# Interleaving per-block layer-norm statistics, final output and the last table store with the closing message tiles of both graph layers

A Trainium2 kernel in raw Bass, reviewed for correctness before it was run.

## The reference

~~~python
import numpy as np
import jax
import jax.numpy as jnp
def _softmax(x, axis=-1):
    return jax.nn.softmax(x, axis=axis)
def _gelu(x):
    return jax.nn.gelu(x, approximate=True)
def _silu(x):
    return jax.nn.silu(x)
def _sigmoid(x):
    return jax.nn.sigmoid(x)
def _layernorm(x, axis=-1, eps=1e-05):
    m = jnp.mean(x, axis=axis, keepdims=True)
    v = jnp.var(x, axis=axis, keepdims=True)
    return (x - m) / jnp.sqrt(v + eps)
def _scatter_add(tgt, idx, src, axis=0):
    return tgt.at[idx].add(src)
def _segment_sum(src, seg, n):
    return jax.ops.segment_sum(src, seg, n)
kernel_name = 'mk_gnn_preln_d2_gnn_r32_4285ae'
def setup_inputs(seed: int=0):
    np.random.seed(seed)
    _w = jnp.asarray
    def _rec_inputs():
        import jax
        import jax.numpy as jnp
        _gk = jax.random.key(seed)
        x = -0.0002117 + 1 * jax.random.normal(jax.random.fold_in(_gk, 1), (3125, 256), jnp.float32)
        src = jax.random.randint(jax.random.fold_in(_gk, 2), (50000,), 0, 3125, jnp.int32)
        dst = jnp.minimum((3125 * jax.random.uniform(jax.random.fold_in(_gk, 3), (50000,)) ** 2.0).astype(jnp.int32), 99999)
        _o = jnp.argsort(dst, stable=True)
        src = src[_o]
        dst = dst[_o]
        edge_type_8 = jax.random.randint(jax.random.fold_in(_gk, 13), (50000,), 0, 8, jnp.int32)
        edge_weight = jax.random.uniform(jax.random.fold_in(_gk, 14), (50000,), jnp.float32, 0.0, 1)
        return (x, src, dst, edge_type_8, edge_weight)
    x, src, dst, edge_type_8, edge_weight = _rec_inputs()
    def _L0_gnn_setup():
        import jax, jax.numpy as jnp
        import numpy as np
        N_NODES = 3125
        N_EDGES = 100000
        D_IN = 256
        D_OUT = 256
        key = jax.random.key(seed)
        k1, k2, k3, k4, k5, k6 = jax.random.split(key, 6)
        x = jax.random.normal(k1, (N_NODES, D_IN), dtype=jnp.float32)
        edge_src = jax.random.randint(k2, (N_EDGES,), 0, N_NODES, dtype=jnp.int32)
        edge_dst = jax.random.randint(k3, (N_EDGES,), 0, N_NODES, dtype=jnp.int32)
        edge_weight = jax.random.uniform(k4, (N_EDGES,), dtype=jnp.float32)
        weight = jax.random.normal(k5, (D_IN, D_OUT), dtype=jnp.float32) * 0.02
        bias = jax.random.uniform(k6, (D_OUT,), dtype=jnp.float32)
        return {'x': x, 'edge_src': edge_src, 'edge_dst': edge_dst, 'edge_weight': edge_weight, 'weight': weight, 'bias': bias}
    _L0_gnn_all = _L0_gnn_setup()
    _L0_gnn_in = {k: v for k, v in _L0_gnn_all.items() if k in ('weight', 'bias')}
    del _L0_gnn_all
    def _L1_gnn_setup():
        import jax, jax.numpy as jnp
        import numpy as np
        N_NODES = 50000
        N_EDGES = 25000
        D_IN = 256
        D_OUT = 256
        N_REL = 8
        key = jax.random.key(seed)
        k_x, k_ei, k_et, k_w = jax.random.split(key, 4)
        x = jax.random.normal(k_x, (N_NODES, D_IN), dtype=jnp.float32)
        edge_index = jax.random.randint(k_ei, (2, N_EDGES), 0, N_NODES, dtype=jnp.int32)
        edge_type = jax.random.randint(k_et, (N_EDGES,), 0, N_REL, dtype=jnp.int32)
        limit = float(np.sqrt(6.0 / (D_IN + D_OUT)))
        weight = jax.random.uniform(k_w, (N_REL, D_IN, D_OUT), dtype=jnp.float32, minval=-limit, maxval=limit)
        bias = jnp.zeros((D_OUT,), dtype=jnp.float32)
        return {'x': x, 'edge_index': edge_index, 'edge_type': edge_type, 'weight': weight, 'bias': bias}
    _L1_gnn_all = _L1_gnn_setup()
    _L1_gnn_in = {k: v for k, v in _L1_gnn_all.items() if k in ('weight', 'bias')}
    del _L1_gnn_all
    return {'x': x, 'src': src, 'dst': dst, 'edge_type_8': edge_type_8, 'edge_weight': edge_weight, 'L0_gnn_weight': _L0_gnn_in['weight'], 'L0_gnn_bias': _L0_gnn_in['bias'], 'L1_gnn_weight': _L1_gnn_in['weight'], 'L1_gnn_bias': _L1_gnn_in['bias']}
def reference(x, src, dst, edge_type_8, edge_weight, L0_gnn_weight, L0_gnn_bias, L1_gnn_weight, L1_gnn_bias):
    import jax
    import jax.numpy as jnp
    def _L0_gnn_ref(x, edge_src, edge_dst, edge_weight, weight, bias):
        import jax, jax.numpy as jnp
        import numpy as np
        N_NODES = 3125
        N_EDGES = 100000
        D_IN = 256
        D_OUT = 256
        support = x @ weight
        msgs = support[edge_src] * edge_weight[:, None]
        out = jax.ops.segment_sum(msgs, edge_dst, num_segments=N_NODES)
        return out + bias
    def _L1_gnn_ref(x, edge_index, edge_type, weight, bias):
        import jax, jax.numpy as jnp
        import numpy as np
        N_NODES = 50000
        N_EDGES = 25000
        D_IN = 256
        D_OUT = 256
        N_REL = 8
        num_nodes = x.shape[0]
        row, col = (edge_index[0], edge_index[1])
        xt = jnp.einsum('ni,rio->rno', x, weight)
        messages = xt[edge_type, col]
        out = jax.ops.segment_sum(messages, row, num_segments=num_nodes)
        return jax.nn.relu(out + bias)
    edge_index = jnp.stack([src, dst])
    h = jnp.maximum(_layernorm(x, axis=-1), 0.0)
    x = x + _L0_gnn_ref(h, src, dst, edge_weight, L0_gnn_weight, L0_gnn_bias)
    h = jnp.maximum(_layernorm(x, axis=-1), 0.0)
    x = x + _L1_gnn_ref(h, edge_index, edge_type_8, L1_gnn_weight, L1_gnn_bias)
    return x
_drawn_inputs = setup_inputs
def setup_inputs(seed=0):
    import zlib
    import numpy as np
    out = dict(_drawn_inputs(seed))
    spreads = {'L1_gnn_bias': (0.0, 0.466)}
    factors = {}
    for name, (base, spread) in spreads.items():
        noise = np.random.default_rng([zlib.crc32(name.encode()), seed]).standard_normal(out[name].shape)
        drawn = base * np.exp(spread * noise) if base else spread * noise
        out[name] = jnp.asarray(drawn.astype(out[name].dtype))
    for name, factor in factors.items():
        out[name] = (out[name] * factor).astype(out[name].dtype)
    return out
~~~

## The kernel before

This version passed the check below.

Parts that the change does not touch are left out, as marked.

~~~python
import concourse.bass as bass
from concourse import mybir
from contextlib import ExitStack
def gnn_kernel(nc, x, src, dst, etype, ew, w0, b0, w1, b1, out):
    f32, i32 = mybir.dt.float32, mybir.dt.int32
    bf16, f16, f32r = mybir.dt.bfloat16, mybir.dt.float16, mybir.dt.float32r
    ALU = mybir.AluOpType
    ACT = mybir.ActivationFunctionType
    AX = mybir.AxisListType
    ds = bass.ds
    P = 128
    N, D = x.shape
    E = src.shape[0]
    R = w1.shape[0]
    KC = D // P
    NB = -(-N // P)
    NFULL = N // P
    NREST = N - NFULL * P
    NP = NB * P
    EP = 125
    EC = E // EP
    T = -(-E // P) + NB
    U = 16
    AHEAD = 8
    TI = T // U
    CI = EC // U
    assert EP * EC == E and TI * U == T and CI * U == EC and CI == NB and TI == CI + 1
    TU = 5
    assert NB % TU == 0 and D == KC * P and P == 128
    SR = 8
    G = 4
    U0 = 2 * G
    STEPS0 = NB + 1
    EC0 = STEPS0 * U0
    SCAT0 = (EC - EC0) // U0
    EC1 = 19 * U
    HALF = NB // 2 + 1
    SCAT1 = (EC - EC1) // U0
    assert (SCAT0 + STEPS0) * U0 == EC and SCAT1 * U0 + EC1 == EC
    LAG = 4
    FR = 2
    RF = 4
    NSF = (5, 2)
    EPS = 1e-5
    KEY_LOW = 16
    table0 = nc.dram_tensor("table0", [NP, D], f32, kind="Internal").ap()
    table1 = nc.dram_tensor("table1", [R * NP, D], f32, kind="Internal").ap()
    tables = (table0, table1)
    scattered = [nc.dram_tensor(f"scattered{i}", [P * T, 2 - i], f32, kind="Internal").ap() for i in range(2)]
    ctx = ExitStack()
    with ctx:
        def sb(name, shape, dt=f32):
            return ctx.enter_context(nc.sbuf_tensor(name, shape, dt))
# ... lines 54 to 59 left out
        def sem(name):
            return ctx.enter_context(nc.semaphore(name))
# ... lines 62 to 141 left out
        bank = [ctx.enter_context(nc.psum_tensor(f"bank{i}", [P, 512], f32)) for i in range(8)]
        TB = (0, 1, 6, 7)
# ... lines 144 to 149 left out
        RANK = bank[7]
        def message_bank(u):
            return bank[2 + u // 2 % 4][:, u % 2 * D:(u % 2 + 1) * D]
        RING = 8
# ... lines 154 to 216 left out
        def _(sp):
            def edges(a):
                return a.rearrange("(p c) -> p c", p=EP)
            sp.dma_start(dst_i[:, :], edges(dst)).then_inc(s_dst, 16)
            sp.dma_start(src_i[:, :], edges(src)).then_inc(s_edges, 16)
            sp.dma_start(type_i[:, :], edges(etype)).then_inc(s_edges, 16)
            sp.dma_start(ew_f[:, :], edges(ew)).then_inc(s_edges, 16)
            sp.wait_ge(s_zero, 1)
            for i in range(2):
                parts = 4 >> i
                sp.dma_start(scattered[i].rearrange("(p a t) k -> p a (t k)", p=P, a=parts),
                             zeros16[:, :].bitcast(f32).rearrange("p (a t) -> p a t", a=1)
                             .broadcast_to([P, parts, T // 2])).then_inc(s_zeroed, 16)
            sp.wait_ge(s_const, 2)
            sp.dma_start(x_sb[0:NREST, NFULL, :], x[NFULL * P:N, :]).then_inc(s_x, 16)
            sp.dma_start(x_sb[:, 0:NFULL, :],
                         x[0:NFULL * P, :].rearrange("(b p) d -> p b d", p=P)).then_inc(s_x, 16)
            sp.dma_start(w0_sb[:, :, :], w0.rearrange("(k p) d -> p k d", p=P)).then_inc(s_w, 16)
            sp.dma_start(bias0[:, :], b0.partition_broadcast(P)).then_inc(s_bias, 16)
            sp.dma_start(bias1[:, :], b1.partition_broadcast(P)).then_inc(s_bias, 16)
            with sp.Fori(0, NB) as b:
                sp.wait_ge(s_staged[0], b + 1)
                sp.dma_start(table0[ds(b * P, P), :], stage0).then_inc(s_stored0, 16)
            for u in range(U0):
                sp.wait_ge(s_scat[u], 16 * SCAT0)
            sp.dma_start(back, scattered[0].rearrange("(p t) k -> p t k", p=P)).then_inc(s_back[0], 16)
            sp.wait_ge(s_place, 1)
            for k in range(KC):
                sp.dma_start(w1_sb[:, k, :, :],
                             w1[:, k * P:(k + 1) * P, :].rearrange("r p d -> p r d")).then_inc(s_w, 16)
            table1_rows = table1.rearrange("(r n) d -> n r d", r=R)
            with sp.Fori(0, NB // TU) as i:
                for u in range(TU):
                    sp.wait_ge(s_bankfree[1], i * (TU * G1) + (u + 1) * G1)
                    sp.dma_start(table1_rows[ds(i * (TU * P) + u * P, P), :, :],
                                 stage1[:, u, :, :]).then_inc(s_stored1[u], 16)
            for g in range(NB // TU):
                sp.wait_ge(s_final, g + 1)
                full = min((g + 1) * TU, NFULL)
                sp.dma_start(out[g * TU * P:full * P, :].rearrange("(b p) d -> p b d", p=P),
                             x1_sb[:, g * TU:full, :]).then_inc(s_out, 16)
            sp.dma_start(out[NFULL * P:N, :], x1_sb[0:NREST, NFULL, :]).then_inc(s_out, 16)
            sp.wait_ge(s_out, 16 * (NB // TU + 1))
        @block.gpsimd
        def _(pool):
            allow = dict(allow_small_or_imprecise_dtypes=True)
            nc.gpsimd.iota(iota_p[:, :], pattern=[[1, P]], base=0, channel_multiplier=0, **allow)
            nc.gpsimd.iota(iota_g16[:, :, :], pattern=[[1, P], [0, G]], base=0, channel_multiplier=0, **allow)
            nc.gpsimd.iota(iota_t16[:, :], pattern=[[1, T]], base=0, channel_multiplier=0, **allow)
            nc.gpsimd.iota(part[:, :], pattern=[[0, 1]], base=0, channel_multiplier=1, **allow)
            nc.gpsimd.memset(zeros16[:, :], 0.0).then_inc(s_zero, 1)
            nc.gpsimd.memset(eps_t[:, :], EPS)
            nc.gpsimd.memset(ones[:, :], 1.0).then_inc(s_const, 1)
            nc.gpsimd.memset(x_sb[:, NFULL, :], 0.0).then_inc(s_const, 1)
            def scatter_columns(layer, i, first):
                fields = pay if layer == 0 else pay1.rearrange("p (c k) -> p c k", k=1)
                places = place if layer == 0 else place1
                width = 2 - layer
                for u in range(U0):
                    if u % G == 0:
                        if not first:
                            for v in range(u, u + G):
                                pool.wait_ge(s_scat[v], i * 16 + layer * 16 * SCAT0)
                        nc.gpsimd.tensor_copy(pay_ring[:, u:u + G, 0:width], fields[:, ds(i * U0 + u, G), :])
                        nc.gpsimd.tensor_copy(place_ring[:, u:u + G],
                                              places[:, ds(i * U0 + u, G)]).then_inc(s_payring, 1)
                        pool.wait_ge(s_payring, i * (U0 // G) + (u // G + 1 + layer * SCAT0 * (U0 // G)))
                        pool.nop(nofuse=True)
                    pool.indirect_dma_start(
                        out=scattered[layer][:, :],
                        out_offset=bass.IndirectOffsetOnAxis(ap=place_ring[:, u:u + 1], axis=0),
                        in_=pay_ring[:, u, 0:width], in_offset=None).then_inc(s_scat[u], 16)
            pool.wait_ge(s_zeroed, 32)
            pool.wait_ge(s_pay, 1)
            scatter_columns(0, 0, True)
            with pool.Fori(1, SCAT0) as i:
                scatter_columns(0, i, False)
            for layer in range(2):
                if layer == 0:
                    pool.wait_ge(s_stored0, 16 * NB)
                else:
                    pool.wait_ge(s_pay, 2)
                    with pool.Fori(0, SCAT1) as i:
                        scatter_columns(1, i, False)
                    for u in range(U0):
                        pool.wait_ge(s_scat[u], 16 * (SCAT0 + SCAT1))
                    pool.wait_ge(s_msg, T)
                    pool.dma_start(back1, scattered[1].rearrange("(p t) k -> p (t k)", p=P)).then_inc(s_back[1], 16)
                    for u in range(TU):
                        pool.wait_ge(s_stored1[u], 16 * (NB // TU))
                with pool.Fori(0, TI) as i:
                    for u in range(U):
                        if u % RF == 0:
                            pool.wait_ge(s_idx, i * (U // RF) + (u // RF + layer * (T // RF) + 1))
                            pool.nop(nofuse=True)
                        pool.indirect_dma_start(
                            out=rows[:, u, :], out_offset=None, in_=tables[layer][:, :],
                            in_offset=bass.IndirectOffsetOnAxis(ap=idx_ring[:, u:u + 1], axis=0),
                        ).then_inc(s_gather[u], 16)
        @block.scalar
        def _(act):
            steps = [0]
# ... lines 319 to 324 left out
            def mean(b):
                nc.scalar.activation(x1_sb[:, ds(b, 1), :], x_sb[:, ds(b, 1), :], ACT.Identity, scale=-1.0 / D,
                                     accum_out=st_mean[:, ds(b, 1)]).then_inc(s_stats[0], 1)
            def deviation(b):
                nc.scalar.activation(x1_sb[:, ds(b, 1), :], x_sb[:, ds(b, 1), :], ACT.Square,
                                     bias=st_mean[:, ds(b, 1)],
                                     accum_out=st_sq[:, ds(b, 1)]).then_inc(s_stats[0], 1)
            mean(0)
            with act.Fori(1, NB) as b:
                mean(b)
            act.wait_ge(s_stats[0], NB)
            deviation(0)
            with act.Fori(1, NB) as b:
                deviation(b)
            act.wait_ge(s_stats[0], 2 * NB)
            nc.scalar.activation(st_std[:, :], st_sq[:, :], ACT.Sqrt, bias=eps_t[:, 0:1],
                                 scale=1.0 / D).then_inc(s_std[0], 1)
            act.wait_ge(s_norm[0], 1)
            def ew_fields(i, u):
                act.wait_ge(s_ohp, i * (U0 // G) + (u // G + 1))
                for v in range(u, u + G):
                    for k in range(2):
                        last = nc.scalar.activation(oh_f[3 + k][:, u // G % FR, :, v % G],
                                                    oh_p[:, u // G % FR, :, v % G], ACT.Copy,
                                                    scale=ew_part[k][:, ds(i * U0 + v, 1)])
                    last.then_inc(s_fieldready, 1)
            act.wait_ge(s_ewpart, 1)
            def table0_block(b, first):
                nc.scalar.activation(h_ring[:, 0, :], x_sb[:, ds(b, 1), :], ACT.Relu, bias=shift[:, ds(b, 1)],
                                     scale=rstd[:, ds(b, 1)]).then_inc(s_h[0], 1)
                ew_fields(b, 0)
                act.wait_ge(s_tp[0], b + 1)
# ... lines 357 to 362 left out
            table0_block(0, True)
            with act.Fori(1, NB) as b:
                table0_block(b, False)
            for u in range(0, U0, G):
                ew_fields(NB, u)
            def refill(layer, u, t):
                nc.scalar.activation(idx_ring[:, u:u + RF], idx[layer][:, ds(t, RF)], ACT.Copy).then_inc(s_idx, 1)
            def hi_fields(i, u):
                act.wait_ge(s_ohp, i * (U // G) + (u // G + 1 + EC0 // G))
                for v in range(u, u + G):
                    nc.scalar.activation(oh_f[0][:, u // G % FR, :, v % G], oh_p[:, u // G % FR, :, v % G],
                                         ACT.Copy, scale=hi[1][:, ds(i * U + v, 1)]).then_inc(s_fieldready, 1)
            def feed(layer, i, last, sort=False):
                for u in range(U):
                    if sort and u % G == 0:
                        hi_fields(i, u)
                    if layer == 0 and not (last and u + AHEAD >= U):
                        if u % AHEAD == 0:
                            act.wait_ge(s_ohm, i * (U // AHEAD) + (u // AHEAD + 2))
                        scaled((u + AHEAD) % U, i * U + (u + AHEAD))
                    if u % RF == RF - 1 and not last:
                        act.wait_ge(s_msg, i * U + (u + 1 + layer * T))
                        refill(layer, u + 1 - RF, i * U + (u + 1 - RF + U))
            def scaled(u, t):
                nc.scalar.activation(oh_m[:, u, :], oh_m[:, u, :], ACT.Copy,
                                     scale=ew_s[:, ds(t, 1)]).then_inc(s_ohw, 1)
            for layer in range(2):
                if layer == 1:
                    def norm_part(n, part):
                        act.wait_ge(s_stats[1], n)
                        nc.scalar.activation(st_std[:, part], st_sq[:, part], ACT.Sqrt, bias=eps_t[:, 0:1],
                                             scale=1.0 / D).then_inc(s_std[1], 1)
                        act.wait_ge(s_norm[1], n)
                    def hidden(u, b):
                        nc.scalar.activation(h_ring[:, u, :], x1_sb[:, ds(b, 1), :], ACT.Relu,
                                             bias=shift[:, ds(b, 1)], scale=rstd[:, ds(b, 1)]).then_inc(s_h[1], 1)
                    def high_part(i, u):
                        act.wait_ge(s_tp[1], i * TU + (u + 1))
                        nc.scalar.activation(hT_hi[:, u, :, :], transposed(u), ACT.Copy).then_inc(s_hT[1], 1)
                    norm_part(1, slice(0, TU))
                    for u in range(TU):
                        hidden(u, u)
                    for u in range(TU):
                        high_part(0, u)
                    norm_part(2, slice(TU, NB))
                    for u in range(TU):
                        hidden(u, TU + u)
                    def hidden_group(i, last):
                        for u in range(TU):
                            act.wait_ge(s_mm[1], i * (TU * G1) + (u + 1 - TU) * G1)
                            high_part(i, u)
                            if not last:
                                hidden(u, i * TU + (u + TU))
                    with act.Fori(1, NB // TU - 1) as i:
                        hidden_group(i, False)
                    hidden_group(NB // TU - 1, True)
                act.wait_ge(s_index[layer], 1)
                if layer == 1:
                    act.wait_ge(s_msg, T)
                for u in range(0, U, RF):
                    if layer == 0 and u == U - RF:
                        act.wait_ge(s_decoded[0], 1)
                    refill(layer, u, u)
                if layer == 0:
# ... lines 427 to 429 left out
                    act.wait_ge(s_x1, NB)
                    nc.scalar.activation(agg1[:, :, :], bias1[:, :].rearrange("p (b d) -> p b d", b=1)
                                         .broadcast_to([P, NB, D]), ACT.Copy).then_inc(s_agginit, 1)
                if layer == 0:
                    with act.Fori(0, EC1 // U) as i:
                        feed(0, i, False, True)
                    feed(0, EC1 // U, False)
                    act.wait_ge(s_w, 16 * (1 + KC))
                    act.wait_ge(s_sorted[1], 1)
                    act.wait_ge(s_pay, 2)
                    for k in range(KC):
                        nc.scalar.activation(w1_hi[:, k, :, :], w1_sb[:, k, :, :], ACT.Copy).then_inc(s_whi, 1)
                with act.Fori(0 if layer else EC1 // U + 1, TI - 1) as i:
                    feed(layer, i, False)
                feed(layer, TI - 1, True)
        @block.vector
        def _(dve):
            steps = [0]
            def step(ins):
                steps[0] += 1
                ins.then_inc(s_dve, 1)
                dve.wait_ge(s_dve, steps[0])
            V = nc.vector
            dve.sem_inc(s_acc, 1)
            dve.wait_ge(s_const, 1)
            V.tensor_scalar(before[:, :], iota_p[:, :], part[:, 0:1], None, ALU.is_gt)
            V.tensor_scalar(upto[:, :], iota_p[0:NB, 0:NB], part[0:NB, 0:1], None, ALU.is_ge)
            step(V.tensor_scalar(ident[:, :], iota_p[:, :], part[:, 0:1], None, ALU.is_equal))
            V.sem_inc(s_ident, 1)
            def buckets(layer):
                node = dst_i if layer == 0 else src_i
                step(V.tensor_scalar(tmp_i[:, :], node[:, :], 7, None, ALU.logical_shift_right))
                step(V.tensor_copy(bucket[:, :], tmp_i[:, :]))
            def keys(layer):
                key_hi = pos_t[layer]
                node, other = (dst_i, src_i) if layer == 0 else (src_i, dst_i)
                step(V.tensor_scalar(tmp_i[:, :], node[:, :], P - 1, None, ALU.bitwise_and))
                step(V.tensor_copy(key_lo[:, :], tmp_i[:, :]))
                if layer == 0:
# ... lines 469 to 537 left out
            def sort_tile(layer, c, u):
                V.tensor_scalar(oh_t[:, u % SR, :], iota_t16[0:EP, :], pos_t[layer][:, ds(c, 1)], None,
                                ALU.is_equal).then_inc(s_sortready, 1)
            def hold_keys(layer):
# ... lines 542 to 544 left out
                step(V.tensor_copy(part_hi, bank[0][:, 0:T]))
                step(V.scalar_tensor_tensor(key, part_hi, float(KEY_LOW * P), bank[1][:, 0:T],
                                            ALU.mult, ALU.add))
            def decode(layer):
                if layer == 0:
                    hold_keys(0)
                dec_i, dec_j = (free0[:, k * T:(k + 1) * T].bitcast(i32) for k in (0, 1))
                dec_f, dec_g = (free0[:, k * T:(k + 1) * T] for k in (2, 3))
                dve.wait_ge(s_back[layer], 16)
                if layer == 0:
                    step(V.tensor_tensor(dec_f, dec_f, back[:, :, 0], ALU.add))
                else:
                    step(V.tensor_tensor(dec_f, key_hold, back1, ALU.add))
                step(V.tensor_copy(dec_i, dec_f))
                step(V.tensor_scalar(dec_j, dec_i, 7, None, ALU.logical_shift_right))
                step(V.tensor_copy(dec_g, dec_j))
                V.tensor_scalar(idx[layer][:, :], dec_g, -float(KEY_LOW), 0.0, ALU.add,
                                ALU.max).then_inc(s_index[layer], 1)
                step(V.tensor_scalar(dec_j, dec_i, P - 1, None, ALU.bitwise_and))
                step(V.tensor_copy(local[layer][:, :], dec_j))
                step(V.tensor_scalar(dec_g, dec_f, 0.0, -2.0 * P, ALU.is_equal, ALU.mult))
                step(V.tensor_tensor(local[layer][:, :], local[layer][:, :], dec_g, ALU.add))
                if layer == 0:
                    step(V.tensor_copy(dec_g, bank[2][:, 0:T]))
                    step(V.tensor_tensor(dec_g, dec_g, bank[3][:, 0:T], ALU.add))
                    step(V.tensor_tensor(dec_g, dec_g, bank[4][:, 0:T], ALU.add))
                    step(V.tensor_tensor(ew_s[:, :], dec_g, back[:, :, 1], ALU.add))
                V.sem_inc(s_decoded[layer], 1)
            def one_hots(layer, t, u):
                own = [P, AHEAD, P]
                V.tensor_tensor(oh_m[:, u:u + AHEAD, :],
                                iota_p[:, :].rearrange("p (a m) -> p a m", a=1).broadcast_to(own),
                                local[layer][:, ds(t, AHEAD)].rearrange("p (a m) -> p a m", m=1).broadcast_to(own),
                                ALU.is_equal).then_inc(s_ohm, 1)
            dve.wait_ge(s_dst, 16)
            buckets(0)
            with dve.Fori(0, NB // TU) as i:
                for u in range(TU):
                    masks(i * TU + u).then_inc(s_mask, 1)
# ... lines 584 to 614 left out
            def init_block(b):
                V.tensor_tensor(x1_sb[:, ds(b, 1), :], x_sb[:, ds(b, 1), :],
                                bias0[:, :].rearrange("p (b d) -> p b d", b=1), ALU.add).then_inc(s_x1, 1)
            dve.wait_ge(s_std[0], 1)
            step(V.reciprocal(rstd[:, :], st_std[:, :]))
            step(V.tensor_tensor(shift[:, :], st_mean[:, :], rstd[:, :], ALU.mult))
# ... lines 621 to 644 left out
            V.sem_inc(s_place, 1)
            own1 = slice(EC1, EC)
            step(V.scalar_tensor_tensor(pay1, hi[1][:, own1], float(KEY_LOW * P), lo16[1][:, own1],
                                        ALU.mult, ALU.add))
            step(V.scalar_tensor_tensor(place1, pos_p[1][:, own1], float(T), pos_t[1][:, own1],
                                        ALU.mult, ALU.add))
            V.sem_inc(s_pay, 1)
            dve.wait_ge(s_x1, NB)
            def offsets(layer, t):
                _, offs = nc.values_load_multi_w_load_instructions(
                    tile_off[layer][0:1, ds(t, LAG)], engines=[mybir.EngineType.DVE], min_val=0,
                    max_val=(NB - 1) * D, skip_runtime_bounds_check_because="totals() clamps them")
                return offs
            def accumulate(layer, off, u, n):
                acc = (x1_sb if layer == 0 else agg1)[:, :, :].rearrange("p b d -> p (b d)")
                dve.wait_ge(s_acc, n + 1)
                V.tensor_tensor(acc[:, ds(off, D)], acc[:, ds(off, D)], message_bank(u), ALU.add).then_inc(s_acc, 1)
            def message_group(layer, i, first, last, sort):
                for u in range(U):
                    if u % LAG == 0 and (u >= LAG or not first):
                        offs = offsets(layer, i * U + (u - LAG))
                    if sort and u % G == 0:
                        sort_fields(1, i, u)
                    if u % 2 == 0 and (u >= LAG or not first):
                        dve.wait_ge(s_msg, i * U + (u - LAG + layer * T + 2))
                    if sort:
                        sort_tile(1, i * U + u, u)
                    if u % AHEAD == LAG and not (last and u + AHEAD > U):
                        one_hots(layer, i * U + (u + AHEAD - LAG), (u + AHEAD - LAG) % U)
                    if u >= LAG or not first:
                        accumulate(layer, offs[u % LAG], (u - LAG) % U, i * U + (u - LAG + layer * T))
                if last:
                    offs = offsets(layer, i * U + (U - LAG))
                    for u in range(U - LAG, U):
                        if u % 2 == 0:
                            dve.wait_ge(s_msg, i * U + (u + 2 + layer * T))
                        accumulate(layer, offs[u % LAG], u, i * U + (u + layer * T))
            message_group(0, 0, True, False, True)
            with dve.Fori(1, EC1 // U) as i:
                message_group(0, i, False, False, True)
            hold_keys(1)
            with dve.Fori(EC1 // U, TI - 3) as i:
                message_group(0, i, False, False, False)
            for k in range(KC):
                message_group(0, TI - 3 + k, False, False, False)
                dve.wait_ge(s_whi, k + 1)
                V.tensor_tensor(w1_lo[:, k, :, :], w1_sb[:, k, :, :], w1_hi[:, k, :, :].bitcast(f32),
                                ALU.subtract).then_inc(s_wlo, 1)
            message_group(0, TI - 1, False, True, False)
            dve.wait_ge(s_acc, T + 1)
            def stats(b):
                V.bn_stats(bn6[:, b, :], x1_sb[:, b, :]).then_inc(s_agg[0], 1)
            def mean_and_var(part):
                dve.wait_ge(s_agg[0], part.stop)
                V.tensor_tensor(st_mean[:, part], bn6[:, part, 1], bn6[:, part, 4], ALU.add)
                V.tensor_tensor(st_sq[:, part], bn6[:, part, 2], bn6[:, part, 5], ALU.add)
                step(V.tensor_tensor(st_sum[:, part], bn6[:, part, 1], bn6[:, part, 4], ALU.subtract))
                step(V.tensor_tensor(st_sum[:, part], st_sum[:, part], st_sum[:, part], ALU.mult))
                V.scalar_tensor_tensor(st_sq[:, part], st_sum[:, part], D / 4.0, st_sq[:, part],
                                       ALU.mult, ALU.add).then_inc(s_stats[1], 1)
            def scale_and_shift(n, part):
                dve.wait_ge(s_std[1], n)
                step(V.reciprocal(rstd[:, part], st_std[:, part]))
                V.scalar_tensor_tensor(shift[:, part], st_mean[:, part], -0.5, rstd[:, part],
                                       ALU.mult, ALU.mult).then_inc(s_norm[1], 1)
            def low_part(i, u):
                dve.wait_ge(s_hT[1], i * TU + (u + 1))
                V.tensor_tensor(hT_lo[:, u, :, :], transposed(u), hT_hi[:, u, :, :].bitcast(f32),
                                ALU.subtract).then_inc(s_hlo, 1)
            first, others = slice(0, TU), slice(TU, NB)
            for b in range(0, TU):
                stats(b)
            mean_and_var(first)
            for b in range(TU, TU + 2):
                stats(b)
            scale_and_shift(1, first)
            for b in range(TU + 2, 3 * TU):
                stats(b)
            for u in range(TU):
                low_part(0, u)
            for b in range(3 * TU, NB):
                stats(b)
            mean_and_var(others)
            scale_and_shift(2, others)
            def stage_group(i, first, last=False):
                for u in range(TU):
                    if not first:
                        dve.wait_ge(s_stored1[u], i * 16)
                    for g in range(G1):
                        dve.wait_ge(s_mm[1], i * (TU * G1) + (u * G1 + g + 1))
                        V.tensor_copy(stage1[:, u, 2 * g:2 * g + 2, :].rearrange("p r d -> p (r d)"),
                                      table_bank(g)[:, :]).then_inc(s_bankfree[1], 1)
                    if not last:
                        low_part(i + 1, u)
            stage_group(0, True)
            with dve.Fori(1, NB // TU - 1) as i:
                stage_group(i, False)
            decode(1)
            stage_group(NB // TU - 1, False, True)
            dve.wait_ge(s_agginit, 1)
            one_hots(1, 0, 0)
            message_group(1, 0, True, False, False)
            with dve.Fori(1, TI - 1) as i:
                message_group(1, i, False, False, False)
            message_group(1, TI - 1, False, True, False)
            dve.wait_ge(s_acc, 2 * T + 1)
            for g in range(NB // TU):
                own = slice(g * TU, (g + 1) * TU)
                V.scalar_tensor_tensor(x1_sb[:, own, :], agg1[:, own, :], 0.0, x1_sb[:, own, :],
                                       ALU.max, ALU.add).then_inc(s_final, 1)
        @block.tensor
        def _(pe):
            TE = nc.tensor
            pe.sem_inc(s_sortfree, SR)
            def rank_products(layer):
                if layer == 0:
                    pe.wait_ge(s_const, 1)
                    pe.wait_ge(s_ident, 1)
                pe.wait_ge(s_rowtot[layer], 1)
                kw = dict(start=True, stop=True)
                TE.matmul(RANK[:, 0:NB], ones[0:EP, :], row_tot[:, :], **kw)
                TE.matmul(RANK[:, 32:32 + NB], before[0:EP, :], row_tot[:, :], **kw)
# ... lines 767 to 771 left out
            def sum_places(layer):
                own = (slice(0, EP), slice(0, EC))
                pe.wait_ge(s_placed, layer * NB + 1)
                TE.matmul(RANK[own], zeros16[0:EP, 0:EP], zeros16[own], start=True, stop=False)
                with pe.Fori(0, NB // TU) as i:
                    for u in range(TU):
                        b = i * TU + u
                        pe.wait_ge(s_placed, b + (layer * NB + 1))
                        TE.matmul(RANK[own], ident[0:EP, 0:EP], scan3[:, ds(b, 1), :], start=False, stop=False)
                TE.matmul(RANK[own], zeros16[0:EP, 0:EP], zeros16[own],
                          start=False, stop=True).then_inc(s_possum[layer], 1)
            def transposes(i, u, first):
                pe.wait_ge(s_h[1], i * TU + (u + 1))
                if u == TU - 1 or not first:
                    pe.wait_ge(s_hlo, i * TU + (1 if u == TU - 1 else 0 if u == 0 else u + 1 - TU))
                for k in range(KC):
                    last = TE.transpose(transposed(u)[:, k, :], h_ring[:, u, k * P:(k + 1) * P], ident[:, :])
                last.then_inc(s_tp[1], 1)
            def table_rows(i, u, first):
                pe.wait_ge(s_hlo, i * TU + (u + 1))
                for g in range(G1):
                    if not (first and u == 0):
                        pe.wait_ge(s_bankfree[1], i * (TU * G1) + (u * G1 + g + 1 - G1))
                    for k in range(KC):
                        for j, (h, w) in enumerate(((hT_hi, w1_hi), (hT_hi, w1_lo), (hT_lo, w1_hi))):
                            last = TE.matmul(table_bank(g)[:, :], h[:, u, k, :],
                                             w[:, k, 2 * g:2 * g + 2, :].rearrange("p r d -> p (r d)"),
                                             start=(k + j == 0), stop=(k == KC - 1 and j == 2))
                    last.then_inc(s_mm[1], 1)
            def table():
                pe.wait_ge(s_wlo, KC)
# ... lines 803 to 813 left out
            def sort_edges(layer, kind):
# ... lines 815 to 817 left out
                if kind == "close":
                    last.then_inc(s_sorted[layer], 1)
            def sort_tile(layer, u, n1):
                pe.wait_ge(s_fieldready, n1)
                pe.wait_ge(s_sortready, n1)
                for k in range(NSF[layer]):
                    last = TE.matmul(bank[k][:, 0:T], oh_f[k][:, u // G % FR, :, u % G], oh_t[:, u % SR, :],
                                     start=False, stop=False)
                last.then_inc(s_sortfree, 1)
            def message(layer, i, u, first):
                n1 = i * U + (u + 1 + layer * T)
                if layer == 0:
                    pe.wait_ge(s_ohw, n1)
                else:
                    pe.wait_ge(s_ohm, i * (U // AHEAD) + (u // AHEAD + 1 + T // AHEAD))
                pe.wait_ge(s_gather[u], i * 16 + 16 * (1 + layer * TI))
                if u % 2 == 0 and not (first and u < RING and layer == 0):
                    pe.wait_ge(s_acc, i * U + (u + 3 - RING + layer * T))
                TE.matmul(message_bank(u), oh_m[:, u, :], rows[:, u, :],
                          start=True, stop=True).then_inc(s_msg, 1)
            rank_products(0)
            pe.wait_ge(s_zero, 1)
            sum_places(0)
            pe.wait_ge(s_w, 16)
            sort_edges(0, "open")
            def sort_group(i, block=True):
                for u in range(U0):
                    sort_tile(0, u, i * U0 + (u + 1))
                    if block and u == 1:
                        pe.wait_ge(s_h[0], i + 1)
                        for k in range(KC):
                            last = TE.transpose(bank_h0[:, k, :], h_ring[:, 0, k * P:(k + 1) * P],
                                                ident[:, :])
                        last.then_inc(s_tp[0], 1)
                    if block and u == 4:
                        pe.wait_ge(s_hT[0], i + 1)
                        for k in range(KC):
                            last = TE.matmul(bank[6][:, 0:D], hT_ring[:, 0, k, :], w0_sb[:, k, :],
                                             start=(k == 0), stop=(k == KC - 1))
                        last.then_inc(s_mm[0], 1)
            with pe.Fori(0, HALF) as i:
                sort_group(i)
# ... lines 860 to 866 left out
            sort_edges(1, "open")
            def group(layer, i, first, sort):
                for u in range(U):
                    message(layer, i, u, first)
# ... lines 871 to 882 left out
_INS = ['x', 'src', 'dst', 'edge_type_8', 'edge_weight', 'L0_gnn_weight', 'L0_gnn_bias', 'L1_gnn_weight', 'L1_gnn_bias']
_OUTS = [((3125, 256), 'float32')]
def kernel(**inputs):
# ... lines 886 to 891 left out
    for name in _INS:
        a = _np.ascontiguousarray(inputs[name])
        arrays[f"in_{name}_dram"] = a
        args.append(nc.dram_tensor(f"in_{name}_dram", a.shape, _mybir.dt.from_np(a.dtype), kind="ExternalInput").ap())
    for i, (shape, dtype) in enumerate(_OUTS):
        dt = _mybir.dt.from_np(_np.dtype(dtype))
        args.append(nc.dram_tensor(f"out_{i}_dram", shape, dt, kind="ExternalOutput").ap())
# ... lines 899 to 902 left out
~~~

## The change

The change shortens the serial tails of both layers. `DONE[b]` bounds the tile count after which node block b can receive no more messages. That lets the layer-norm statistics (layer 0) and the relu-and-residual output (layer 1) of each block run between the last accumulations instead of after them. The first square root moves ahead of the last message group and the first shift into it, the last table block is stored in four pieces as its banks are evacuated, and one copy is dropped from `decode`.

~~~diff
--- before.py
+++ after.py
@@ -24,8 +24,9 @@
     AHEAD = 8
     TI = T // U
     CI = EC // U
     assert EP * EC == E and TI * U == T and CI * U == EC and CI == NB and TI == CI + 1
+    DONE = [(E + (P - 1) * (b + 1)) // P for b in range(NB)]
     TU = 5
     assert NB % TU == 0 and D == KC * P and P == 128
     SR = 8
     G = 4
@@ -244,18 +245,27 @@
             for k in range(KC):
                 sp.dma_start(w1_sb[:, k, :, :],
                              w1[:, k * P:(k + 1) * P, :].rearrange("r p d -> p r d")).then_inc(s_w, 16)
             table1_rows = table1.rearrange("(r n) d -> n r d", r=R)
-            with sp.Fori(0, NB // TU) as i:
+            def store_block(i, u):
+                sp.wait_ge(s_bankfree[1], i * (TU * G1) + (u + 1) * G1)
+                sp.dma_start(table1_rows[ds(i * (TU * P) + u * P, P), :, :],
+                             stage1[:, u, :, :]).then_inc(s_stored1[u], 16)
+            with sp.Fori(0, NB // TU - 1) as i:
                 for u in range(TU):
-                    sp.wait_ge(s_bankfree[1], i * (TU * G1) + (u + 1) * G1)
-                    sp.dma_start(table1_rows[ds(i * (TU * P) + u * P, P), :, :],
-                                 stage1[:, u, :, :]).then_inc(s_stored1[u], 16)
+                    store_block(i, u)
+            for u in range(TU - 1):
+                store_block(NB // TU - 1, u)
+            for g in range(G1):
+                sp.wait_ge(s_bankfree[1], (NB - 1) * G1 + g + 1)
+                sp.dma_start(table1_rows[(NB - 1) * P:NB * P, 2 * g:2 * g + 2, :],
+                             stage1[:, TU - 1, 2 * g:2 * g + 2, :]).then_inc(s_stored1[TU - 1], 16)
             for g in range(NB // TU):
-                sp.wait_ge(s_final, g + 1)
+                sp.wait_ge(s_final, min((g + 1) * TU, NFULL))
                 full = min((g + 1) * TU, NFULL)
                 sp.dma_start(out[g * TU * P:full * P, :].rearrange("(b p) d -> p b d", p=P),
                              x1_sb[:, g * TU:full, :]).then_inc(s_out, 16)
+            sp.wait_ge(s_final, NB)
             sp.dma_start(out[NFULL * P:N, :], x1_sb[0:NREST, NFULL, :]).then_inc(s_out, 16)
             sp.wait_ge(s_out, 16 * (NB // TU + 1))
         @block.gpsimd
         def _(pool):
@@ -302,9 +312,9 @@
                         pool.wait_ge(s_scat[u], 16 * (SCAT0 + SCAT1))
                     pool.wait_ge(s_msg, T)
                     pool.dma_start(back1, scattered[1].rearrange("(p t) k -> p (t k)", p=P)).then_inc(s_back[1], 16)
                     for u in range(TU):
-                        pool.wait_ge(s_stored1[u], 16 * (NB // TU))
+                        pool.wait_ge(s_stored1[u], 16 * (NB // TU + (G1 - 1) * (u == TU - 1)))
                 with pool.Fori(0, TI) as i:
                     for u in range(U):
                         if u % RF == 0:
                             pool.wait_ge(s_idx, i * (U // RF) + (u // RF + layer * (T // RF) + 1))
@@ -385,27 +395,27 @@
                         refill(layer, u + 1 - RF, i * U + (u + 1 - RF + U))
             def scaled(u, t):
                 nc.scalar.activation(oh_m[:, u, :], oh_m[:, u, :], ACT.Copy,
                                      scale=ew_s[:, ds(t, 1)]).then_inc(s_ohw, 1)
+            def std_part(n, part):
+                act.wait_ge(s_stats[1], n)
+                nc.scalar.activation(st_std[:, part], st_sq[:, part], ACT.Sqrt, bias=eps_t[:, 0:1],
+                                     scale=1.0 / D).then_inc(s_std[1], 1)
             for layer in range(2):
                 if layer == 1:
-                    def norm_part(n, part):
-                        act.wait_ge(s_stats[1], n)
-                        nc.scalar.activation(st_std[:, part], st_sq[:, part], ACT.Sqrt, bias=eps_t[:, 0:1],
-                                             scale=1.0 / D).then_inc(s_std[1], 1)
-                        act.wait_ge(s_norm[1], n)
                     def hidden(u, b):
                         nc.scalar.activation(h_ring[:, u, :], x1_sb[:, ds(b, 1), :], ACT.Relu,
                                              bias=shift[:, ds(b, 1)], scale=rstd[:, ds(b, 1)]).then_inc(s_h[1], 1)
                     def high_part(i, u):
                         act.wait_ge(s_tp[1], i * TU + (u + 1))
                         nc.scalar.activation(hT_hi[:, u, :, :], transposed(u), ACT.Copy).then_inc(s_hT[1], 1)
-                    norm_part(1, slice(0, TU))
+                    act.wait_ge(s_norm[1], 1)
                     for u in range(TU):
                         hidden(u, u)
                     for u in range(TU):
                         high_part(0, u)
-                    norm_part(2, slice(TU, NB))
+                    std_part(2, slice(TU, NB))
+                    act.wait_ge(s_norm[1], 2)
                     for u in range(TU):
                         hidden(u, TU + u)
                     def hidden_group(i, last):
                         for u in range(TU):
@@ -440,8 +450,10 @@
                     for k in range(KC):
                         nc.scalar.activation(w1_hi[:, k, :, :], w1_sb[:, k, :, :], ACT.Copy).then_inc(s_whi, 1)
                 with act.Fori(0 if layer else EC1 // U + 1, TI - 1) as i:
                     feed(layer, i, False)
+                if layer == 0:
+                    std_part(1, slice(0, TU))
                 feed(layer, TI - 1, True)
         @block.vector
         def _(dve):
             steps = [0]
@@ -556,10 +568,9 @@
                 else:
                     step(V.tensor_tensor(dec_f, key_hold, back1, ALU.add))
                 step(V.tensor_copy(dec_i, dec_f))
                 step(V.tensor_scalar(dec_j, dec_i, 7, None, ALU.logical_shift_right))
-                step(V.tensor_copy(dec_g, dec_j))
-                V.tensor_scalar(idx[layer][:, :], dec_g, -float(KEY_LOW), 0.0, ALU.add,
+                V.tensor_scalar(idx[layer][:, :], dec_j, -float(KEY_LOW), 0.0, ALU.add,
                                 ALU.max).then_inc(s_index[layer], 1)
                 step(V.tensor_scalar(dec_j, dec_i, P - 1, None, ALU.bitwise_and))
                 step(V.tensor_copy(local[layer][:, :], dec_j))
                 step(V.tensor_scalar(dec_g, dec_f, 0.0, -2.0 * P, ALU.is_equal, ALU.mult))
@@ -658,9 +669,9 @@
             def accumulate(layer, off, u, n):
                 acc = (x1_sb if layer == 0 else agg1)[:, :, :].rearrange("p b d -> p (b d)")
                 dve.wait_ge(s_acc, n + 1)
                 V.tensor_tensor(acc[:, ds(off, D)], acc[:, ds(off, D)], message_bank(u), ALU.add).then_inc(s_acc, 1)
-            def message_group(layer, i, first, last, sort):
+            def message_group(layer, i, first, last, sort, summed=None):
                 for u in range(U):
                     if u % LAG == 0 and (u >= LAG or not first):
                         offs = offsets(layer, i * U + (u - LAG))
                     if sort and u % G == 0:
@@ -672,29 +683,31 @@
                     if u % AHEAD == LAG and not (last and u + AHEAD > U):
                         one_hots(layer, i * U + (u + AHEAD - LAG), (u + AHEAD - LAG) % U)
                     if u >= LAG or not first:
                         accumulate(layer, offs[u % LAG], (u - LAG) % U, i * U + (u - LAG + layer * T))
+                        if summed:
+                            summed(i * U + (u - LAG + 1))
                 if last:
                     offs = offsets(layer, i * U + (U - LAG))
                     for u in range(U - LAG, U):
                         if u % 2 == 0:
                             dve.wait_ge(s_msg, i * U + (u + 2 + layer * T))
                         accumulate(layer, offs[u % LAG], u, i * U + (u + layer * T))
+                        if summed:
+                            summed(i * U + u + 1)
             message_group(0, 0, True, False, True)
             with dve.Fori(1, EC1 // U) as i:
                 message_group(0, i, False, False, True)
             hold_keys(1)
             with dve.Fori(EC1 // U, TI - 3) as i:
                 message_group(0, i, False, False, False)
+            def stats(b):
+                V.bn_stats(bn6[:, b, :], x1_sb[:, b, :]).then_inc(s_agg[0], 1)
             for k in range(KC):
                 message_group(0, TI - 3 + k, False, False, False)
                 dve.wait_ge(s_whi, k + 1)
                 V.tensor_tensor(w1_lo[:, k, :, :], w1_sb[:, k, :, :], w1_hi[:, k, :, :].bitcast(f32),
                                 ALU.subtract).then_inc(s_wlo, 1)
-            message_group(0, TI - 1, False, True, False)
-            dve.wait_ge(s_acc, T + 1)
-            def stats(b):
-                V.bn_stats(bn6[:, b, :], x1_sb[:, b, :]).then_inc(s_agg[0], 1)
             def mean_and_var(part):
                 dve.wait_ge(s_agg[0], part.stop)
                 V.tensor_tensor(st_mean[:, part], bn6[:, part, 1], bn6[:, part, 4], ALU.add)
                 V.tensor_tensor(st_sq[:, part], bn6[:, part, 2], bn6[:, part, 5], ALU.add)
@@ -711,20 +724,23 @@
                 dve.wait_ge(s_hT[1], i * TU + (u + 1))
                 V.tensor_tensor(hT_lo[:, u, :, :], transposed(u), hT_hi[:, u, :, :].bitcast(f32),
                                 ALU.subtract).then_inc(s_hlo, 1)
             first, others = slice(0, TU), slice(TU, NB)
-            for b in range(0, TU):
-                stats(b)
-            mean_and_var(first)
-            for b in range(TU, TU + 2):
-                stats(b)
-            scale_and_shift(1, first)
-            for b in range(TU + 2, 3 * TU):
-                stats(b)
+            def norm(t):
+                for b in range(NB):
+                    if DONE[b] == t or (b == NB - 1 and t == T):
+                        if t == T:
+                            dve.wait_ge(s_acc, T + 1)
+                        stats(b)
+                        if b == TU - 1:
+                            mean_and_var(first)
+                if t == (TI - 1) * U:
+                    scale_and_shift(1, first)
+            for t in range(DONE[0], (TI - 1) * U - LAG + 1):
+                norm(t)
+            message_group(0, TI - 1, False, True, False, norm)
             for u in range(TU):
                 low_part(0, u)
-            for b in range(3 * TU, NB):
-                stats(b)
             mean_and_var(others)
             scale_and_shift(2, others)
             def stage_group(i, first, last=False):
                 for u in range(TU):
@@ -745,14 +761,18 @@
             one_hots(1, 0, 0)
             message_group(1, 0, True, False, False)
             with dve.Fori(1, TI - 1) as i:
                 message_group(1, i, False, False, False)
-            message_group(1, TI - 1, False, True, False)
-            dve.wait_ge(s_acc, 2 * T + 1)
-            for g in range(NB // TU):
-                own = slice(g * TU, (g + 1) * TU)
-                V.scalar_tensor_tensor(x1_sb[:, own, :], agg1[:, own, :], 0.0, x1_sb[:, own, :],
-                                       ALU.max, ALU.add).then_inc(s_final, 1)
+            def output(t):
+                for b in range(NB):
+                    if DONE[b] == t or (b == NB - 1 and t == T):
+                        if t == T:
+                            dve.wait_ge(s_acc, 2 * T + 1)
+                        V.scalar_tensor_tensor(x1_sb[:, b, :], agg1[:, b, :], 0.0, x1_sb[:, b, :],
+                                               ALU.max, ALU.add).then_inc(s_final, 1)
+            for t in range(DONE[0], (TI - 1) * U - LAG + 1):
+                output(t)
+            message_group(1, TI - 1, False, True, False, output)
         @block.tensor
         def _(pe):
             TE = nc.tensor
             pe.sem_inc(s_sortfree, SR)
~~~

## The check

The check is the build for the chip, then a run in the instruction-level simulator with its race detector on. The run must end, and the outputs must be finite and agree with the reference within bounds. The ways it can end:

A. it passes
B. a data race: two accesses to the same memory (SBUF, PSUM or DRAM) that nothing orders, a PSUM bank conflict among them
C. a semaphore race: a wait that different increments can meet, or an increment or clear that is not ordered with a wait and can change what the wait sees
D. deadlock or hang: instructions wait on each other for ever, whether the build finds the cycle, the simulator stops, or the run times out
E. NaN or inf turns up in an output or on the way
F. wrong values: finite, but they differ from the reference by more than the check allows
G. a read of memory that was never written or still holds another tile's data, or an access out of bounds
H. the build refuses the kernel: no space, an operand or instruction that the hardware rules do not allow, or a check of the builder such as low-precision accumulation
I. the chip stops the program with an error

## The review, before the run

Constants: E=50000, NB=25, T=391+25=416, TI=26, U=16, LAG=4, NFULL=24. G1 is not shown; eight relations at two per bank make it 4.

**DONE and the hook (least trusted).** `DONE[b] = (50000 + 127*(b+1)) // 128` gives 391 for b=0, rises by one per block, and reaches 53175//128 = 415 for b=24. T is 416.

The guard is `DONE[b] == t or (b == NB - 1 and t == T)`. In the last group (i=25) the main loop calls the hook with t=397..412. The tail calls it with 413, 414, 415 and 416. Block 24 therefore fires twice, at 415 without a wait and at 416 after `wait_ge(s_acc, T + 1)`.

**Output, layer 1.** `output` is not idempotent: it sets x1[24] = max(agg1[24],0) + x1[24]. A second pass adds the relu term again to rows 3072..3124.

`s_final` is incremented 26 times, and the first pass over block 24 is the 25th. SP waits `sp.wait_ge(s_final, NB)`, which that first pass satisfies, and starts the DMA from `x1_sb[0:NREST, NFULL, :]`. DVE then runs accumulate(415) and writes `x1_sb[:, 24, :]` again. DVE never waits on `s_out`, so nothing orders that write against the DMA's read.

The first pass also reads `agg1[:, 24, :]` right after accumulate(414). Total tiles should be near 403, so tile 414 is padding, clamped to offset (NB-1)*D, which is block 24. Its write is awaited only by accumulate(415)'s `wait_ge(s_acc, n + 1)`. The read is a same-engine read-after-write with no semaphore. The Trainium skill's VectorE page says the drain does not make that safe.

**Stats, layer 0.** The same pattern holds: `stats(24)` at t=415 reads x1_sb[24] behind the unawaited accumulate(414). The second `stats(24)` makes `s_agg[0]` 26, while `mean_and_var(others)` waits only for 25, so the second write of bn6[24] is not what it waits on.

**PSUM message banks.** `s_norm[1]`=1 used to come after `wait_ge(s_acc, T + 1)`. It now comes at t=400. It releases ACT's `hidden`, then `s_h[1]`, then PE's `transposes`.

PE's last message wait is s_acc >= 409 (accumulate 407). The `u == TU - 1` wait on `s_hlo` suggests four transpose slots; whether they use banks 2..5, which are the message banks, is not shown. If so, a transpose can overwrite bank 2 while accumulate(408) reads it. The PE side is unchanged in the diff and partly unseen.

**Other blocks.** The bound sum(ceil(c/128)) <= DONE[b] holds. The hook for b<24 follows an accumulation into a later block, and earlier accumulations are ordered by the `s_acc` chain. These are safe if actual addresses are compared.

**std_part(1) against deadlock.** ACT's feed(0,24) needs s_msg 400 and s_ohm 51. DVE's group 24 supplies both without entering group 25: PE tile 398 needs s_acc 393, and accumulates through 395 are issued. `mean_and_var(first)` at t=395 precedes the last group, so `scale_and_shift(1, first)` at t=400 is reachable. No cycle.

**Table stores.** `s_stored1[4]` gets 4 loop stores plus 4 pieces, 128, matching 16*(5+3). The other slots get 80. DVE's wait for 64 precedes the split pieces. The bankfree waits 97..100 match the last block's four copies. Safe.

**Output waits for g=0..4.** They are 5, 10, 15, 20 and 24, in ascending block order. Safe. The `s_out` total stays 96.

**decode.** `idx` now reads int32 `dec_j`, which VectorE converts; the values are small. The next instruction overwrites `dec_j`, a same-engine write-after-read on an in-order engine. This is a small doubt.

**Layout, NaN, bounds.** Slices `[:, b, :]` are in range, and no unwritten buffer is read in the lines shown.

The doubled relu would be a value error, but the DMA may read before it lands. The race detector should speak first.

A 2, B 82, C 2, D 1, E 1, F 9, G 1, H 1, I 1.

Forecast: B

## The result

The version failed with a data race.

~~~text
RaceCondition: Single-core race (core 0)
WRITE(oh_m) without proper synchronization with prior op READ(oh_m) which is DVE instruction #670, but this WRITE is only synchronized with DVE instructions through #669.
Prior Instruction I-2197 : DVE TensorScalarPtr wait:S[s_dve]>=70 out=[dt.int32@idx0_set:[[416, 128], [1, 416]]] in=[dt.int32@oh_m_set+416:[[2048, 128], [1, 416]], -16, 0] op0=AluOpType.add reverse0=False op1=AluOpType.max reverse1=False apply_transpose=False is_tensor_scalar_addr=False is_scalar_tensor_tensor=False is_tensor_tensor_scan=False negate_second_output=False  update:S[s_index0]++1
Current Instruction I-2198 : DVE TensorScalarPtr out=[dt.int32@oh_m_set+416:[[2048, 128], [1, 416]]] in=[dt.int32@oh_m_set:[[2048, 128], [1, 416]], 127] op0=AluOpType.bitwise_and reverse0=False op1=AluOpType.bypass reverse1=False apply_transpose=False is_tensor_scalar_addr=False is_scalar_tensor_tensor=False is_tensor_tensor_scan=False negate_second_output=False  update:S[s_dve]++1
  Fi
~~~

## The repair

A later version passed the same check. Against the failing version:

~~~diff
--- before.py
+++ after.py
@@ -19,19 +19,19 @@
     NP = NB * P
     EP = 125
     EC = E // EP
     T = -(-E // P) + NB
     U = 16
     AHEAD = 8
     TI = T // U
     CI = EC // U
     assert EP * EC == E and TI * U == T and CI * U == EC and CI == NB and TI == CI + 1
-    DONE = [(E + (P - 1) * (b + 1)) // P for b in range(NB)]
+    DONE = [(E + (P - 1) * (b + 1)) // P + 1 for b in range(NB - 1)] + [T]
     TU = 5
     assert NB % TU == 0 and D == KC * P and P == 128
     SR = 8
     G = 4
     U0 = 2 * G
     STEPS0 = NB + 1
     EC0 = STEPS0 * U0
     SCAT0 = (EC - EC0) // U0
     EC1 = 19 * U
@@ -565,20 +565,20 @@
                 dve.wait_ge(s_back[layer], 16)
                 if layer == 0:
                     step(V.tensor_tensor(dec_f, dec_f, back[:, :, 0], ALU.add))
                 else:
                     step(V.tensor_tensor(dec_f, key_hold, back1, ALU.add))
                 step(V.tensor_copy(dec_i, dec_f))
                 step(V.tensor_scalar(dec_j, dec_i, 7, None, ALU.logical_shift_right))
                 V.tensor_scalar(idx[layer][:, :], dec_j, -float(KEY_LOW), 0.0, ALU.add,
                                 ALU.max).then_inc(s_index[layer], 1)
-                step(V.tensor_scalar(dec_j, dec_i, P - 1, None, ALU.bitwise_and))
-                step(V.tensor_copy(local[layer][:, :], dec_j))
+                step(V.tensor_scalar(dec_g.bitcast(i32), dec_i, P - 1, None, ALU.bitwise_and))
+                step(V.tensor_copy(local[layer][:, :], dec_g.bitcast(i32)))
                 step(V.tensor_scalar(dec_g, dec_f, 0.0, -2.0 * P, ALU.is_equal, ALU.mult))
                 step(V.tensor_tensor(local[layer][:, :], local[layer][:, :], dec_g, ALU.add))
                 if layer == 0:
                     step(V.tensor_copy(dec_g, bank[2][:, 0:T]))
                     step(V.tensor_tensor(dec_g, dec_g, bank[3][:, 0:T], ALU.add))
                     step(V.tensor_tensor(dec_g, dec_g, bank[4][:, 0:T], ALU.add))
                     step(V.tensor_tensor(ew_s[:, :], dec_g, back[:, :, 1], ALU.add))
                 V.sem_inc(s_decoded[layer], 1)
             def one_hots(layer, t, u):
@@ -721,19 +721,19 @@
                 V.scalar_tensor_tensor(shift[:, part], st_mean[:, part], -0.5, rstd[:, part],
                                        ALU.mult, ALU.mult).then_inc(s_norm[1], 1)
             def low_part(i, u):
                 dve.wait_ge(s_hT[1], i * TU + (u + 1))
                 V.tensor_tensor(hT_lo[:, u, :, :], transposed(u), hT_hi[:, u, :, :].bitcast(f32),
                                 ALU.subtract).then_inc(s_hlo, 1)
             first, others = slice(0, TU), slice(TU, NB)
             def norm(t):
                 for b in range(NB):
-                    if DONE[b] == t or (b == NB - 1 and t == T):
+                    if DONE[b] == t:
                         if t == T:
                             dve.wait_ge(s_acc, T + 1)
                         stats(b)
                         if b == TU - 1:
                             mean_and_var(first)
                 if t == (TI - 1) * U:
                     scale_and_shift(1, first)
             for t in range(DONE[0], (TI - 1) * U - LAG + 1):
                 norm(t)
@@ -758,19 +758,19 @@
             decode(1)
             stage_group(NB // TU - 1, False, True)
             dve.wait_ge(s_agginit, 1)
             one_hots(1, 0, 0)
             message_group(1, 0, True, False, False)
             with dve.Fori(1, TI - 1) as i:
                 message_group(1, i, False, False, False)
             def output(t):
                 for b in range(NB):
-                    if DONE[b] == t or (b == NB - 1 and t == T):
+                    if DONE[b] == t:
                         if t == T:
                             dve.wait_ge(s_acc, 2 * T + 1)
                         V.scalar_tensor_tensor(x1_sb[:, b, :], agg1[:, b, :], 0.0, x1_sb[:, b, :],
                                                ALU.max, ALU.add).then_inc(s_final, 1)
             for t in range(DONE[0], (TI - 1) * U - LAG + 1):
                 output(t)
             message_group(1, TI - 1, False, True, False, output)
         @block.tensor
         def _(pe):
~~~

## Which parts matter

Each of these was run through the same check:

- the repair without its part at lines 730 to 730 (from `if DONE[b] == t or (b == NB - 1 and t == T):`) of the failing version: passed the check
- the repair without its part at lines 767 to 767 (from `if DONE[b] == t or (b == NB - 1 and t == T):`) of the failing version: passed the check
- only the part of the repair at lines 574 to 575 (from `step(V.tensor_scalar(dec_j, dec_i, P - 1, None, ALU.bitwise_and))`) of the failing version: failed with a data race ("RaceCondition: Single-core race (core 0) / READ(x1_sb) without proper synchronization with prior op WRITE(x1_sb) which is DVE instruction #1642, but this READ is only synchronized with DVE instructions through #1640. / Prior Instruction I-3449 : DVE TensorTensor out=[dt.float32@x1_sb_set:R[DVE_tmp_3452][[6400, 128], [1, 256]]] in=[dt.float32@x1_sb_set:R[DVE_tmp_3452][[6400, 128], [1, 256]], dt.float32@bank5_set:[[512, 128], [1, 256]]] op=AluOpType.add  update:S[s_acc]++1")
- the repair without its part at lines 28 to 28 (from `DONE = [(E + (P - 1) * (b + 1)) // P for b in range(NB)]`) of the failing version: failed with a data race ("RaceCondition: Single-core race (core 0) / READ(x1_sb) without proper synchronization with prior op WRITE(x1_sb) which is DVE instruction #1642, but this READ is only synchronized with DVE instructions through #1640. / Prior Instruction I-3449 : DVE TensorTensor out=[dt.float32@x1_sb_set:R[DVE_tmp_3452][[6400, 128], [1, 256]]] in=[dt.float32@x1_sb_set:R[DVE_tmp_3452][[6400, 128], [1, 256]], dt.float32@bank5_set:[[512, 128], [1, 256]]] op=AluOpType.add  update:S[s_acc]++1")
- only the part of the repair at lines 28 to 28 (from `DONE = [(E + (P - 1) * (b + 1)) // P for b in range(NB)]`) of the failing version: failed with a data race, as before
- only the part of the repair at lines 730 to 730 (from `if DONE[b] == t or (b == NB - 1 and t == T):`) of the failing version: failed with a data race, as before

## Why

**The reported race.** The tool names two consecutive DVE instructions in `decode(0)`.

- The prior one is `V.tensor_scalar(idx[layer][:, :], dec_j, -float(KEY_LOW), 0.0, ALU.add, ALU.max)`. In the message this is add -16, max 0, then `update:S[s_index0]++1`.
- The current one is `step(V.tensor_scalar(dec_j, dec_i, P - 1, None, ALU.bitwise_and))`.
- Both touch `oh_m_set+416`. T is 416, so that is slot 1 of the scratch, which is `dec_j`. The definition of `free0` is not printed, but the message places it on `oh_m`.

`step` increments `s_dve` and waits for it. The idx instruction increments only `s_index`, and DVE waits for nothing after it. The last wait, `S[s_dve]>=70`, covers the shift, which is #669. The idx read is #670. The AND then overwrites `dec_j` with its reader still unconfirmed.

Before the change, idx read `dec_g`, a copy of `dec_j`. The copy was an awaited step, so the AND could overwrite `dec_j`. The next write of `dec_g` came after two more awaited steps. Removing the copy moved an unawaited read onto the next instruction's destination.

**The second race.** With only lines 574 to 575 repaired, the check fails on `x1_sb`.

- `DONE[b]` is 391 + b, so `DONE[24]` is 415.
- In the last group `norm(t)` runs just after accumulate(t-1). That accumulate's own wait, `s_acc >= n + 1`, covers only the accumulates before it.
- In the tail of the last group the order is accumulate(413), stats(23) at t=414, accumulate(414), stats(24) at t=415. The hook's own wait on `s_acc` applies only at t=416.

This fits "#1642" against "through #1640": accumulate(413) is #1640, stats(23) is #1641 and accumulate(414) is #1642. Tile 414 has u=14, which uses bank5 from column 0, as printed.

Tiles 398 and 406 fit the same spacing, bank and columns. They precede reads of blocks 8 and 16. Block 24 is the likely one, because offsets are clamped to `(NB - 1) * D` and tile 414 is probably padding. The reading instruction is not printed, so this choice is inferred.

**What the repair does.** Lines 574 to 575 write the AND result into `dec_g.bitcast(i32)`. Idx does not read it, and `dec_j` is not written again in that call. This cures the first race.

Line 28 sets `DONE[24]` to T, where the `s_acc` wait is taken. It adds 1 to every other block. Then the accumulate before the hook has itself waited for the last tile that could belong to block b. This is a cure that no longer depends on slack in the bound.

The runs support both parts. Without line 28 the `x1_sb` race remains. With line 28 alone the check fails as before.

The guard edits at 730 and 767 are not needed: the repair passes without either one. Once `DONE[24]` equals T, the clause `(b == NB - 1 and t == T)` repeats the first clause. Dropping both guard edits together was not run.

**Not settled.** The runs do not separate the `+ 1` from the `[T]` in line 28. In the failing version block 24 is also handled twice in `output`, at 415 and 416, which by the code adds its relu term twice. The output DMA could be released after the first pass, by the 25th `s_final`. No run is shown to have failed there.

## On a chip

For the `decode` write-after-read, nothing shown establishes harm; the Trainium skill's page "VectorE: DVE Perf Modes" measures same-engine read-after-write, not this direction. That page does report stale reads for a DVE instruction that reads what the one just before it wrote, which is the pattern of stats(24) behind accumulate(414). The doubled `output` of block 24 could, by the code's arithmetic, leave rows 3072 to 3124 wrong on a chip if its second pass lands before the output DMA reads them (not run).

## The review in hindsight

The letter was right, but the reported race was rated a small doubt. The review wrote: "The next instruction overwrites `dec_j`, a same-engine write-after-read on an in-order engine. This is a small doubt." It gave weight to in-order issue. The code argues otherwise: `decode` wraps nearly every instruction in `step`, which waits on `s_dve`, while the idx instruction increments only `s_index`. The deleted copy had kept that unawaited read off `dec_j`.

The place it trusted least held a real second race. Its step "`stats(24)` at t=415 reads x1_sb[24] behind the unawaited accumulate(414)" fits the `x1_sb` failure seen once `decode` alone was repaired. It led with the layer 1 output, where no run is shown to have failed.

Its suspicion about PSUM message banks did not hold under the check. The repair keeps `scale_and_shift(1, first)` at t=400, leaves the PE code alone, and passes.

## What to carry to other kernels

When a scratch copy is removed, find the next write to the buffer that the consumer now reads, and name the wait that covers that consumer. Same-engine program order did not satisfy the race detector here, for write-after-read or for read-after-write. When work is hooked in after iteration t-1 of a chain where each iteration waits only for the previous one, iteration t-1 itself is still unconfirmed. Check whether the hook needs an explicit wait or a delay by one iteration; for a delay, check that the iteration in between writes nothing the hook reads. Check the last index on its own.
